# # Rebalancing of the layernorm prologue between GpSimd and VectorE, and of the first row block's score shift between VectorE and ScalarE

A Trainium2 kernel in raw Bass, reviewed for correctness before it was run.

## The reference

~~~python
import numpy as np
import jax
import jax.numpy as jnp
def _softmax(x, axis=-1):
    return jax.nn.softmax(x, axis=axis)
def _gelu(x):
    return jax.nn.gelu(x, approximate=True)
def _silu(x):
    return jax.nn.silu(x)
def _sigmoid(x):
    return jax.nn.sigmoid(x)
def _layernorm(x, axis=-1, eps=1e-05):
    m = jnp.mean(x, axis=axis, keepdims=True)
    v = jnp.var(x, axis=axis, keepdims=True)
    return (x - m) / jnp.sqrt(v + eps)
def _scatter_add(tgt, idx, src, axis=0):
    return tgt.at[idx].add(src)
def _segment_sum(src, seg, n):
    return jax.ops.segment_sum(src, seg, n)
kernel_name = 'mk_adj_preln_d1_adj_r2_953be4'
def setup_inputs(seed: int=0):
    np.random.seed(seed)
    _w = jnp.asarray
    def _rec_inputs():
        import jax
        import jax.numpy as jnp
        _gk = jax.random.key(seed)
        x = -0.0005207 + 1.001 * jax.random.normal(jax.random.fold_in(_gk, 1), (8192, 128), jnp.float32)
        _a = jax.random.bernoulli(jax.random.fold_in(_gk, 2), 0.00195312, (8192, 8192))
        adj = _a.astype(jnp.int32)
        return (x, adj)
    x, adj = _rec_inputs()
    def _L0_gnn_setup():
        import jax, jax.numpy as jnp
        import numpy as np
        ALPHA = 0.2
        key = jax.random.key(seed)
        k1, k2, k3, k4 = jax.random.split(key, 4)
        N, Fin, Fout = (4096, 128, 128)
        h = jax.random.normal(k1, (N, Fin), dtype=jnp.float32)
        adj = jax.random.randint(k2, (N, N), 0, 2, dtype=jnp.int32)
        wlim = np.sqrt(6.0 / (Fin + Fout)).astype(np.float32)
        W = jax.random.uniform(k3, (Fin, Fout), dtype=jnp.float32, minval=-wlim, maxval=wlim)
        alim = np.sqrt(6.0 / (2 * Fout + 1)).astype(np.float32)
        a = jax.random.uniform(k4, (2 * Fout, 1), dtype=jnp.float32, minval=-alim, maxval=alim)
        return {'h': h, 'adj': adj, 'W': W, 'a': a}
    _L0_gnn_all = _L0_gnn_setup()
    _L0_gnn_in = {k: v for k, v in _L0_gnn_all.items() if k in ('W', 'a')}
    del _L0_gnn_all
    return {'x': x, 'adj': adj, 'L0_gnn_W': _L0_gnn_in['W'], 'L0_gnn_a': _L0_gnn_in['a']}
def reference(x, adj, L0_gnn_W, L0_gnn_a):
    import jax
    import jax.numpy as jnp
    def _L0_gnn_ref(h, adj, W, a):
        import jax, jax.numpy as jnp
        import numpy as np
        ALPHA = 0.2
        Fout = W.shape[1]
        Wh = h @ W
        a1, a2 = (a[:Fout, 0], a[Fout:, 0])
        f1 = Wh @ a1
        f2 = Wh @ a2
        e = jax.nn.leaky_relu(f1[:, None] + f2[None, :], negative_slope=ALPHA)
        e = jnp.where(adj == 0, -jnp.inf, e)
        attention = jax.nn.softmax(e, axis=1)
        h_prime = attention @ Wh
        return h_prime
    h = jnp.maximum(_layernorm(x, axis=-1), 0.0)
    x = x + _L0_gnn_ref(h, adj, L0_gnn_W, L0_gnn_a)
    return x
_drawn_inputs = setup_inputs
def setup_inputs(seed=0):
    import zlib
    import numpy as np
    out = dict(_drawn_inputs(seed))
    spreads = {}
    factors = {}
    for name, (base, spread) in spreads.items():
        noise = np.random.default_rng([zlib.crc32(name.encode()), seed]).standard_normal(out[name].shape)
        drawn = base * np.exp(spread * noise) if base else spread * noise
        out[name] = jnp.asarray(drawn.astype(out[name].dtype))
    for name, factor in factors.items():
        out[name] = (out[name] * factor).astype(out[name].dtype)
    return out
~~~

## The kernel before

This version passed the check below.

~~~python
from contextlib import ExitStack
import concourse.bass as bass
from concourse import mybir
ALU = mybir.AluOpType
ACT = mybir.ActivationFunctionType
AX_X = mybir.AxisListType.X
F32 = mybir.dt.float32
F16 = mybir.dt.float16
BF16 = mybir.dt.bfloat16
F8 = mybir.dt.float8e5
I32 = mybir.dt.int32
P = 128
PACK = 4
BANK = 512
CHUNK = PACK * BANK
SLOPE = 0.2
EPS = 1e-5
LOW = 2048.0
TOP = 16384.0
NEG = 3.0e38
SCORE_SCALE = 256.0
ROUND = 12288.0
HALF = 2.0 ** -11
CLAMP = 4000.0
F2_LIMIT = 15.0
SPREAD_LIMIT = 14.0
WH_LIMITS = (2.0 ** -8, 2.0 ** 6)
def gat_kernel(nc, x, adj, W, a, out):
    N, D = x.shape
    Fo = W.shape[1]
    NB = N // P
    NQ = NB // PACK
    NC = N // CHUNK
    QC = CHUNK // (P * PACK)
    GC = PACK * NC
    TMP = 4
    NX = 4
    E1 = Fo + 1
    WC = Fo + 2
    assert D == P and Fo == P and N % CHUNK == 0 and 2 * WC * 2 == WC * 4
    with ExitStack() as ctx:
        def sb(name, shape, dt):
            return ctx.enter_context(nc.sbuf_tensor(name, shape, dt))
        def ps(name, shape, dt):
            return ctx.enter_context(nc.psum_tensor(name, shape, dt))
        def sem(name):
            return ctx.enter_context(nc.semaphore(name))
        x_sb = sb("x_sb", [P, NB, D], F32)
        wh = sb("wh", [P, NB, WC], F32)
        pos = wh.bitcast(F16)
        ht = sb("ht", [P, NB, WC], F32)
        neg = ht.bitcast(F16)
        f2row = sb("f2row", [P, N], F32)
        adj_sb = sb("adj_sb", [P, NC, CHUNK], I32)
        code = sb("code", [P, 4, CHUNK], F8)
        codet = sb("codet", [P, 2, CHUNK], BF16)
        mpos = sb("mpos", [P, 2, CHUNK], F16)
        mneg = sb("mneg", [P, 2, CHUNK], F16)
        ident = sb("ident", [P, P], F32)
        wx = sb("wx", [P, WC], F32)
        wt = sb("wt", [P, P], F32)
        a_sb = sb("a_sb", [P, 2], F32)
        mean = sb("mean", [P, NB], F32)
        rstd = sb("rstd", [P, NB], F32)
        small = sb("small", [P, 4, NB], F32)
        low = sb("low", [P, 1], F32)
        norms = sb("norms", [P, 1], F32)
        lim = sb("lim", [P, 3], F32)
        glim = sb("glim", [P, 3], F32)
        gs = sb("gs", [P, 8], F32)
        flag = sb("flag", [P, 1], I32)
        f1q = sb("f1q", [P, NB], F32)
        f1c = sb("f1c", [P, 2], F32)
        vu = sb("vu", [P, 2, NB], F32)
        U = sb("U", [P, NB], F32)
        V = sb("V", [P, NB], F32)
        Ul = sb("Ul", [P, NB], F32)
        Vl = sb("Vl", [P, NB], F32)
        num = sb("num", [P, 2, E1], F32)
        inv = sb("inv", [P, 2], F32)
        tmp = sb("tmp", [P, TMP, PACK, E1], F32)
        gm = sb("gm", [P, 6], F32)
        drop = mpos.bitcast(F32)
        score = mneg.bitcast(F32)
        probt = codet.bitcast(F32)
        acc = ps("acc", [P, 4, BANK], F32)
        stage = ps("stage", [P, 4, BANK], F32)
        s = {n: sem(n) for n in (
            "x_loaded0", "x_loaded1", "x_loaded2", "x_loaded3", "w_loaded", "a_loaded",
            "adj_loaded0", "adj_loaded1", "adj_loaded2", "adj_loaded3",
            "ident_zero", "ident_ready", "chunk_read", "rows_done", "out_stored",
            "dve_step", "act_step", "limits_ready", "limits_reduced", "flag_ready",
            "sqrt_ready", "var_ready", "rstd_ready", "xn_ready", "centred", "xn_late_ready", "xt_ready", "ht_ready", "whp_ready", "wh_ready",
            "rowp_ready", "row_ready", "wtp_ready", "wt_ready", "wap_ready", "wx_ready",
            "factors_ready", "norms_ready", "bound_ready", "row_even", "act_masks", "exps_ready", "exparg_ready", "scaled_ready", "high_ready", "pos_ready", "neg_ready",
            "f1_ready", "transposed", "evacuated", "masks_ready", "masks_used", "sums_ready", "first_term",
            "term_ready", "g_step", "g_shift", "g_probs", "g_tp", "g_t", "g_sums")}
        adj_loaded = [s[f"adj_loaded{c}"] for c in range(NC)]
        x_loaded = [s[f"x_loaded{c}"] for c in range(NX)]
        x_dram = x.rearrange("(q p s) d -> p q (s d)", p=P, s=PACK)
        out_dram = out.rearrange("(q p s) d -> p q (s d)", p=P, s=PACK)
        adj_dram = adj.rearrange("(q p s) (c k) -> q s c p k", p=P, s=PACK, k=CHUNK)
        xq = x_sb[:].rearrange("p (q s) d -> p q (s d)", s=PACK)
        XP = NQ // NX
        XH = NB // NX // 2
        htb = ht[:].rearrange("p t c -> p (t c)")[:, 0:N].rearrange("p (t k) -> p t k", k=P)
        xn = wh[:].rearrange("p t c -> p (t c)")[:, 0:N].rearrange("p (t k) -> p t k", k=P)
        squares = f2row[:, 0:P]
        stats = f2row[:, P:P + 6 * NB].rearrange("p (t k) -> p t k", k=6)
        f2q = f2row[:].rearrange("p (q k s) -> p q s k", k=P, s=PACK)
        dropv = drop[:].rearrange("p a b -> p (a b)")
        scorev = score[:].rearrange("p a b -> p (a b)")
        probtv = probt[:].rearrange("p a (b c) -> p (a b) c", c=BANK)
        expo = htb.rearrange("p t k -> p (t k)")
        expoq = expo.rearrange("p (q k s) -> p q s k", k=P, s=PACK)
        posv = pos[:].rearrange("p t (h c) -> p t h c", h=2)
        negv = neg[:].rearrange("p t (h c) -> p t h c", h=2)
        block = ctx.enter_context(nc.Block())
        @block.sync
        def _(sp):
            for k in range(2):
                sp.dma_start(xq[:, k * XP:(k + 1) * XP, :],
                             x_dram[:, k * XP:(k + 1) * XP, :]).then_inc(x_loaded[k], 16)
            sp.dma_start(wx[:, 0:Fo], W).then_inc(s["w_loaded"], 16)
            with nc.allow_non_contiguous_dma(reason="the 256 values of a, once"):
                sp.dma_start(a_sb[:], a.rearrange("(c f) o -> f (c o)", c=2)).then_inc(s["a_loaded"], 16)
            for k in range(2, NX):
                sp.dma_start(xq[:, k * XP:(k + 1) * XP, :],
                             x_dram[:, k * XP:(k + 1) * XP, :]).then_inc(x_loaded[k], 16)
            def load(q, r, c):
                sp.dma_start(adj_sb[:, c, :], adj_dram[q, r, c]).then_inc(adj_loaded[c], 16)
            for c in range(NC):
                load(0, 0, c)
            for r in range(1, PACK):
                for c in range(NC):
                    sp.wait_ge(s["chunk_read"], (r - 1) * NC + c + 1)
                    load(0, r, c)
            with sp.Fori(1, NQ) as q:
                for r in range(PACK):
                    for c in range(NC):
                        sp.wait_ge(s["chunk_read"], q * GC + (r - 1) * NC + c + 1)
                        load(q, r, c)
                    if r == 1:
                        sp.wait_ge(s["rows_done"], q * PACK)
                        sp.dma_start(out_dram[:, q - 1, :], xq[:, q - 1, :]).then_inc(s["out_stored"], 16)
            sp.wait_ge(s["rows_done"], NB)
            sp.dma_start(out_dram[:, NQ - 1, :], xq[:, NQ - 1, :]).then_inc(s["out_stored"], 16)
            sp.wait_ge(s["out_stored"], 16 * NQ)
        @block.gpsimd
        def _(pool):
            nc.gpsimd.memset(ident[:], 0.0).then_inc(s["ident_zero"], 1)
            pool.wait_ge(s["ident_zero"], 1)
            nc.gpsimd.affine_select(out=ident[:], in_=ident[:], compare_op=ALU.not_equal, fill=1.0, base=0,
                                    pattern=[[-1, P]], channel_multiplier=1).then_inc(s["ident_ready"], 1)
            for k in range(NX):
                sl = slice((2 * k + 1) * XH, (2 * k + 2) * XH)
                pool.wait_ge(s["rstd_ready"], k + 1)
                nc.gpsimd.tensor_tensor(xn[:, sl, :], x_sb[:, sl, :],
                                        mean[:, sl].unsqueeze(2).to_broadcast([P, XH, D]),
                                        ALU.subtract).then_inc(s["centred"], 1)
                pool.wait_ge(s["centred"], k + 1)
                nc.gpsimd.tensor_tensor(xn[:, sl, :], xn[:, sl, :],
                                        rstd[:, sl].unsqueeze(2).to_broadcast([P, XH, D]),
                                        ALU.mult).then_inc(s["xn_late_ready"], 1)
            pool.wait_ge(s["limits_ready"], 1)
            pool.wait_ge(s["bound_ready"], 1)
            nc.gpsimd.partition_all_reduce(glim[:], lim[:], P,
                                           bass.bass_isa.ReduceOp.max).then_inc(s["limits_reduced"], 1)
            pool.wait_ge(s["flag_ready"], 1)
            fast = pool.value_load(flag[0:1, 0:1], min_val=0, max_val=1)
            with pool.If(fast):
                pool.wait_ge(s["factors_ready"], 1)
                for q in range(NQ):
                    sl, h = slice(q * PACK, (q + 1) * PACK), q * 2 % TMP
                    if 2 * q >= TMP:
                        pool.wait_ge(s["pos_ready"], q - TMP // 2 + 1)
                    nc.gpsimd.tensor_tensor(tmp[:, h:h + 2], wh[:, sl, 0:E1].unsqueeze(1).to_broadcast([P, 2, PACK, E1]),
                                            vu[:, :, sl].unsqueeze(3).to_broadcast([P, 2, PACK, E1]),
                                            ALU.mult).then_inc(s["scaled_ready"], 1)
            with pool.Else():
                pass
        @block.tensor
        def _(pe):
            pe.wait_ge(s["ident_ready"], 1)
            pe.wait_ge(s["w_loaded"], 16)
            nc.tensor.transpose(acc[:, 0, 0:P], wx[:, 0:Fo], ident[:]).then_inc(s["wtp_ready"], 1)
            pe.wait_ge(s["wt_ready"], 1)
            pe.wait_ge(s["a_loaded"], 16)
            nc.tensor.matmul(acc[:, 1, 0:2], wt[:], a_sb[:], start=True, stop=True).then_inc(s["wap_ready"], 1)
            for q in range(NQ + 1):
                if q < NQ:
                    if q % XP < XP // 2:
                        pe.wait_ge(s["xn_ready"], q // XP * (XP // 2) + q % XP + 1)
                    else:
                        pe.wait_ge(s["xn_late_ready"], q // XP + 1)
                    if q >= 2:
                        pe.wait_ge(s["ht_ready"], q - 1)
                    for r in range(PACK):
                        mm = nc.tensor.transpose(stage[:, q % 2, r * P:(r + 1) * P], xn[:, q * PACK + r, :],
                                                 ident[:])
                    mm.then_inc(s["xt_ready"], 1)
                if q >= 1:
                    g = q - 1
                    if g == 0:
                        pe.wait_ge(s["wx_ready"], 1)
                    pe.wait_ge(s["ht_ready"], g + 1)
                    if g >= 2:
                        pe.wait_ge(s["wh_ready"], g - 1)
                    for r in range(PACK):
                        o = acc[:, 2 * (g % 2) + r // 2, (r % 2) * 256:(r % 2) * 256 + WC]
                        mm = nc.tensor.matmul(o, htb[:, g * PACK + r, :], wx[:], start=(r % 2 == 0),
                                              stop=(r % 2 == 1), skip_group_check=True)
                    mm.then_inc(s["whp_ready"], 1)
            def row(q, n):
                if n >= 4:
                    pe.wait_ge(s["row_ready"], n - 3)
                for r in range(PACK):
                    mm = nc.tensor.transpose(acc[:, n % 4, r * P:(r + 1) * P],
                                             wh[:, q * PACK + r, Fo + 1:WC].to_broadcast([P, P]), ident[:])
                mm.then_inc(s["rowp_ready"], 1)
            pe.wait_ge(s["wh_ready"], NQ)
            for q in range(NQ // 2):
                row(q, q)
            pe.wait_ge(s["flag_ready"], 1)
            fast = pe.value_load(flag[0:1, 0:1], min_val=0, max_val=1)
            def transposes(n, b, first=False):
                pe.wait_ge(s["chunk_read"], n + 1)
                if not (first and b < 4):
                    pe.wait_ge(s["evacuated"], n - 3)
                for k in range(QC):
                    mm = nc.tensor.transpose(stage[:, b % 4, k * P:(k + 1) * P],
                                             code[:, b % 4, :].bitcast(F32)[:, k * P:(k + 1) * P], ident[:])
                mm.then_inc(s["transposed"], 1)
            def products(n, b, rb, odd, first=False):
                pe.wait_ge(s["masks_ready"], n + 1)
                if b % 2:
                    pe.wait_ge(s["act_masks"], odd)
                c, parity = b % NC, (b // NC) % 2
                if first and b == 0:
                    pe.wait_ge(s["row_ready"], NQ)
                if c == 0 and not (first and b < 2 * NC):
                    pe.wait_ge(s["rows_done"], rb - 1)
                for k in range(QC):
                    for r in range(PACK):
                        t = (c * QC + k) * PACK + r
                        w = slice((r * QC + k) * P, (r * QC + k + 1) * P)
                        if first and rb == 0 and r == 0:
                            pe.wait_ge(s["neg_ready"], c * QC + k + 1)
                            pe.wait_ge(s["pos_ready"], c * QC + k + 1)
                        st, sp_ = (c == 0 and k == 0 and r == 0), (c == NC - 1 and k == QC - 1 and r == PACK - 1)
                        nc.tensor.matmul(acc[:, 2 * parity, 0:2 * E1], mpos[:, b % 2, w], posv[:, t, :, 0:E1],
                                         start=st, stop=sp_)
                        mm = nc.tensor.matmul(acc[:, 2 * parity + 1, 0:2 * E1], mneg[:, b % 2, w],
                                              negv[:, t, :, 0:E1], start=st, stop=sp_)
                mm.then_inc(s["masks_used"], 1)
            with pe.If(fast):
                for q in range(NQ // 2, NQ):
                    if q == NQ - QC:
                        transposes(0, 0, first=True)
                    row(q, q)
                for b in range(GC):
                    if b == NC - 1:
                        transposes(NC, NC, first=True)
                    products(b, b, b // NC, b // 2 + 1, first=True)
                    ahead = 1 if b < NC - 1 else 2
                    transposes(b + ahead, b + ahead, first=True)
                with pe.Fori(1, NQ - 1) as q:
                    for b in range(GC):
                        transposes(q * GC + b + 2, b + 2)
                        products(q * GC + b, b, q * PACK + b // NC, q * (GC // 2) + b // 2 + 1)
                for b in range(GC):
                    if b < GC - 2:
                        transposes((NQ - 1) * GC + b + 2, b + 2)
                    products((NQ - 1) * GC + b, b, (NQ - 1) * PACK + b // NC, (NQ - 1) * (GC // 2) + b // 2 + 1)
            with pe.Else():
                for q in range(NQ):
                    row(q, NQ // 2 + q)
                with pe.Fori(0, NB) as t:
                    pe.wait_ge(s["g_probs"], t + 1)
                    for q in range(NQ):
                        if q >= 4:
                            pe.wait_ge(s["g_t"], t * NQ + q - 3)
                        for r in range(PACK):
                            mm = nc.tensor.transpose(stage[:, q % 4, r * P:(r + 1) * P], expoq[:, q, r, :], ident[:])
                        mm.then_inc(s["g_tp"], 1)
                        pe.wait_ge(s["g_t"], t * NQ + q + 1)
                        for r in range(PACK):
                            mm = nc.tensor.matmul(acc[:, 0, 0:Fo], probtv[:, q % 4, r * P:(r + 1) * P],
                                                  wh[:, q * PACK + r, 0:Fo], start=(q == 0 and r == 0),
                                                  stop=(q == NQ - 1 and r == PACK - 1))
                    mm.then_inc(s["g_sums"], 1)
        @block.scalar
        def _(act):
            act.wait_ge(s["wtp_ready"], 1)
            nc.scalar.activation(wt[:], acc[:, 0, 0:P], ACT.Copy).then_inc(s["wt_ready"], 1)
            nc.scalar.activation(squares, acc[:, 0, 0:P], ACT.Square,
                                 accum_out=norms[:]).then_inc(s["norms_ready"], 1)
            act.wait_ge(s["norms_ready"], 1)
            nc.scalar.activation(lim[:, 2:3], norms[:], ACT.Sqrt, scale=1.01 * D).then_inc(s["bound_ready"], 1)
            def root(k):
                sl = slice(k * NB // NX, (k + 1) * NB // NX)
                act.wait_ge(s["var_ready"], k + 1)
                nc.scalar.activation(small[:, 1, sl], small[:, 0, sl], ACT.Sqrt).then_inc(s["sqrt_ready"], 1)
            root(0)
            for q in range(NQ + 1):
                if q % XP == 0 and q // XP + 1 < NX:
                    root(q // XP + 1)
                if q < NQ:
                    act.wait_ge(s["xt_ready"], q + 1)
                    nc.scalar.activation(htb[:, q * PACK:(q + 1) * PACK, :],
                                         stage[:, q % 2, :].rearrange("p (t k) -> p t k", k=P),
                                         ACT.Relu).then_inc(s["ht_ready"], 1)
                if q >= 1:
                    g = q - 1
                    act.wait_ge(s["whp_ready"], g + 1)
                    o = wh[:, g * PACK:(g + 1) * PACK, :].rearrange("p (b r) c -> p b r c", b=2)
                    i = acc[:, 2 * (g % 2):2 * (g % 2) + 2, :].rearrange("p b (r c) -> p b r c", r=2)[:, :, :, 0:WC]
                    for b in range(2):
                        mm = nc.scalar.activation(o[:, b], i[:, b], ACT.Copy)
                    mm.then_inc(s["wh_ready"], 1)
            def row(q, n, **how):
                act.wait_ge(s["rowp_ready"], n + 1)
                nc.scalar.activation(f2q[:, q], acc[:, n % 4, :].rearrange("p (s k) -> p s k", k=P), ACT.Copy,
                                     **how).then_inc(s["row_ready"], 1)
            for q in range(NQ // 2):
                row(q, q, scale=SCORE_SCALE, bias=ROUND)
            act.wait_ge(s["flag_ready"], 1)
            fast = act.value_load(flag[0:1, 0:1], min_val=0, max_val=1)
            with act.If(fast):
                act.wait_ge(s["exparg_ready"], 1)
                for k, o in enumerate((vu[:, 1], vu[:, 0], U[:], V[:])):
                    ins = nc.scalar.activation(o, small[:, k, :], ACT.Exp)
                ins.then_inc(s["exps_ready"], 1)
                def high_parts(k):
                    q, parts = k // 2, (negv, posv)[k % 2]
                    act.wait_ge(s["scaled_ready"], k // 2 + 1)
                    nc.scalar.activation(parts[:, q * PACK:(q + 1) * PACK, 0, 0:E1], tmp[:, k % TMP],
                                         ACT.Copy, scale=1.0 / LOW).then_inc(s["high_ready"], 1)
                def odd_masks(n, b):
                    return (n - b) // 2 + b // 2 + 1
                turned = act.alloc_register("transposed_count")
                masked = act.alloc_register("masks_ready_count")
                def evacuate(n, b, looped=False):
                    if looped or n >= 3:
                        if b % 2:
                            act.wait_ge(s["act_masks"], odd_masks(n, b) - 1)
                    if looped:
                        act.wait_ge(s["transposed"], turned)
                        act.wait_ge(s["masks_ready"], masked)
                        act.reg_add(turned, turned, 1)
                        act.reg_add(masked, masked, 1)
                    else:
                        act.wait_ge(s["transposed"], n + 1)
                        if n >= 2:
                            act.wait_ge(s["masks_ready"], n - 1)
                    nc.scalar.activation(
                        codet[:, b % 2, :].rearrange("p (s w) -> p s w", s=PACK),
                        stage[:, b % 4, :].bitcast(F8).rearrange("p (w s) -> p s w", s=PACK),
                        ACT.Sign).then_inc(s["evacuated"], 1)
                def act_mask(n, b, first=False):
                    act.wait_ge(s["evacuated"], n + 1)
                    if not (first and b < 2):
                        act.wait_ge(s["masks_used"], n - 1)
                    nc.scalar.activation(mneg[:, b % 2, :], codet[:, b % 2, :], ACT.Relu, scale=-1.0
                                         ).then_inc(s["act_masks"], 1)
                def first_term(rb, parity, t):
                    act.wait_ge(s["masks_used"], (rb + 1) * NC)
                    nc.scalar.activation(num[:, parity, :], acc[:, 2 * parity, 0:E1], ACT.Copy,
                                         scale=U[:, bass.ds(t, 1)]).then_inc(s["first_term"], 1)
                for c in range(NC):
                    for q in range(c * QC, (c + 1) * QC):
                        if q == c * QC + QC // 2:
                            evacuate(c, c)
                        if q < NQ // 4:
                            for k in (NQ // 2 + 2 * q, NQ // 2 + 2 * q + 1):
                                row(k, k, scale=SCORE_SCALE, bias=ROUND)
                        high_parts(2 * q)
                        high_parts(2 * q + 1)
                    if c % 2:
                        act_mask(c, c, first=c < 2)
                for b in range(NC, GC):
                    evacuate(b, b)
                    if b % NC == 1:
                        first_term(b // NC - 1, (b // NC - 1) % 2, b // NC - 1)
                    if b % 2:
                        act_mask(b, b)
                act.reg_mov(turned, GC + 1)
                act.reg_mov(masked, GC - 1)
                with act.Fori(1, NQ) as q:
                    for b in range(GC):
                        evacuate(q * GC + b, b, looped=True)
                        if b % NC == 1:
                            first_term(q * PACK + b // NC - 1, (b // NC - 1) % 2, q * PACK + b // NC - 1)
                        if b % 2:
                            act_mask(q * GC + b, b)
                first_term(NB - 1, (NB - 1) % 2, NB - 1)
            with act.Else():
                for q in range(NQ):
                    row(q, NQ // 2 + q)
                with act.Fori(0, NB) as t:
                    act.wait_ge(s["g_shift"], t + 1)
                    nc.scalar.activation(expo, expo, ACT.Exp, bias=gm[:, 1:2],
                                         accum_out=gm[:, 2:3]).then_inc(s["g_probs"], 1)
                    for q in range(NQ):
                        act.wait_ge(s["g_tp"], t * NQ + q + 1)
                        nc.scalar.activation(probtv[:, q % 4, :], stage[:, q % 4, :], ACT.Copy).then_inc(s["g_t"], 1)
        @block.vector
        def _(dve):
            steps = [0]
            def then(ins):
                steps[0] += 1
                ins.then_inc(s["dve_step"], 1)
                dve.wait_ge(s["dve_step"], steps[0])
            me, mo = stats[:, :, 1], stats[:, :, 4]
            def statistics(h):
                dve.wait_ge(x_loaded[h], 16)
                for t in range(h * NB // NX, (h + 1) * NB // NX):
                    ins = nc.vector.bn_stats(stats[:, t, :], x_sb[:, t, :])
                then(ins)
            def variance(h):
                sl = slice(h * NB // NX, (h + 1) * NB // NX)
                nc.vector.tensor_tensor(small[:, 0, sl], me[:, sl], mo[:, sl], ALU.subtract)
                nc.vector.tensor_tensor(small[:, 2, sl], stats[:, sl, 2], stats[:, sl, 5], ALU.add)
                then(nc.vector.tensor_tensor(mean[:, sl], me[:, sl], mo[:, sl], ALU.add))
                nc.vector.tensor_scalar(mean[:, sl], mean[:, sl], 0.5, None, ALU.mult)
                then(nc.vector.tensor_tensor(small[:, 1, sl], small[:, 0, sl], small[:, 0, sl], ALU.mult))
                then(nc.vector.tensor_scalar(small[:, 3, sl], small[:, 1, sl], 0.25, EPS, ALU.mult, ALU.add))
                nc.vector.scalar_tensor_tensor(out=small[:, 0, sl], in0=small[:, 2, sl], scalar=1.0 / D,
                                               in1=small[:, 3, sl], op0=ALU.mult, op1=ALU.add
                                               ).then_inc(s["var_ready"], 1)
            def normalise(h):
                sl = slice(h * NB // NX, (h + 1) * NB // NX)
                dve.wait_ge(s["sqrt_ready"], h + 1)
                then(nc.vector.reciprocal(rstd[:, sl], small[:, 1, sl]))
                then(nc.vector.tensor_tensor(small[:, 2, sl], rstd[:, sl], rstd[:, sl], ALU.mult))
                then(nc.vector.tensor_tensor(small[:, 3, sl], small[:, 2, sl], small[:, 0, sl], ALU.mult))
                then(nc.vector.tensor_scalar(small[:, 2, sl], small[:, 3, sl], -0.5, 1.5, ALU.mult, ALU.add))
                nc.vector.tensor_tensor(rstd[:, sl], rstd[:, sl], small[:, 2, sl], ALU.mult
                                        ).then_inc(s["rstd_ready"], 1)
                dve.wait_ge(s["rstd_ready"], h + 1)
                for t in range(2 * h * XH, (2 * h + 1) * XH):
                    ins = nc.vector.tensor_scalar(xn[:, t, :], x_sb[:, t, :], mean[:, t:t + 1],
                                                  rstd[:, t:t + 1], ALU.subtract, ALU.mult)
                    if t % PACK == PACK - 1:
                        ins.then_inc(s["xn_ready"], 1)
            statistics(0)
            variance(0)
            statistics(1)
            variance(1)
            dve.wait_ge(s["wap_ready"], 1)
            nc.vector.tensor_copy(wx[:, Fo:WC], acc[:, 1, 0:2]).then_inc(s["wx_ready"], 1)
            for h in range(NX):
                normalise(h)
                if h + 2 < NX:
                    statistics(h + 2)
                    variance(h + 2)
            f1, f2 = wh[:, :, Fo], wh[:, :, Fo + 1]
            dve.wait_ge(s["wh_ready"], NQ)
            nc.vector.reduce_max(lim[:, 0:1], f2, AX_X)
            then(nc.vector.tensor_reduce(low[:], f2, AX_X, ALU.min))
            nc.vector.tensor_scalar(lim[:, 1:2], low[:], -1.0, None, ALU.mult).then_inc(s["limits_ready"], 1)
            then(nc.vector.tensor_scalar(f1q[:], f1, SCORE_SCALE, None, ALU.mult))
            then(nc.vector.tensor_scalar(f1q[:], f1q[:], CLAMP, -CLAMP, ALU.min, ALU.max))
            then(nc.vector.tensor_scalar(f1q[:], f1q[:], ROUND, ROUND, ALU.add, ALU.subtract))
            then(nc.vector.tensor_scalar(f1q[:], f1q[:], HALF, None, ALU.add))
            dve.wait_ge(s["limits_reduced"], 1)
            F, nF, mW = glim[:, 0:1], glim[:, 1:2], glim[:, 2:3]
            then(nc.vector.tensor_scalar(gs[:, 0:1], F, nF, SPREAD_LIMIT, ALU.add, ALU.is_le))
            then(nc.vector.tensor_scalar(gs[:, 1:2], F, nF, F2_LIMIT, ALU.max, ALU.is_le))
            then(nc.vector.tensor_scalar(gs[:, 2:3], mW, WH_LIMITS[1], gs[:, 1:2], ALU.is_le, ALU.mult))
            then(nc.vector.tensor_scalar(gs[:, 3:4], mW, WH_LIMITS[0], gs[:, 2:3], ALU.is_ge, ALU.mult))
            nc.vector.tensor_scalar(flag[:], gs[:, 3:4], gs[:, 0:1], None, ALU.mult).then_inc(s["flag_ready"], 1)
            dve.wait_ge(s["flag_ready"], 1)
            fast = dve.value_load(flag[0:1, 0:1], min_val=0, max_val=1)
            with dve.If(fast):
                def row_chunk(c):
                    sl = slice(c * CHUNK, (c + 1) * CHUNK)
                    dve.wait_ge(s["row_ready"], (c + 1) * QC)
                    nc.vector.tensor_scalar(f2row[:, sl], f2row[:, sl], ROUND, None, ALU.subtract
                                            ).then_inc(s["row_even"], 1)
                def f1_column(t, rb):
                    nc.vector.tensor_copy(f1c[:, rb % 2:rb % 2 + 1], f1q[:, bass.ds(t, 1)]
                                          ).then_inc(s["f1_ready"], 1)
                nc.vector.tensor_scalar(small[:, 0, :], f2, F, None, ALU.subtract)
                then(nc.vector.tensor_scalar(Ul[:], f1, F, None, ALU.add))
                nc.vector.tensor_scalar(small[:, 1, :], small[:, 0, :], SLOPE, None, ALU.mult)
                nc.vector.tensor_scalar(small[:, 2, :], Ul[:], 0.0, 1.0 - SLOPE, ALU.min, ALU.mult)
                nc.vector.tensor_scalar(small[:, 3, :], Ul[:], 0.0, -(1.0 - SLOPE), ALU.max, ALU.mult
                                        ).then_inc(s["exparg_ready"], 1)
                dve.wait_ge(s["exparg_ready"], 1)
                then(nc.vector.memset(wh[:, :, Fo:E1], 1.0))
                then(nc.vector.tensor_scalar(gs[:, 4:5], mW, 1.0, None, ALU.max))
                then(nc.vector.reciprocal(gs[:, 5:6], gs[:, 4:5]))
                then(nc.vector.tensor_scalar(gs[:, 6:7], gs[:, 5:6], TOP * LOW, None, ALU.mult))
                row_chunk(0)
                f1_column(0, 0)
                dve.wait_ge(s["exps_ready"], 1)
                nc.vector.tensor_scalar(vu[:], vu[:], gs[:, 6:7], None, ALU.mult).then_inc(s["factors_ready"], 1)
                nc.vector.tensor_scalar(Ul[:], U[:], 1.0 / LOW, None, ALU.mult)
                nc.vector.tensor_scalar(Vl[:], V[:], 1.0 / LOW, None, ALU.mult)
                def low_parts(q):
                    sl = slice(q * PACK, (q + 1) * PACK)
                    for k, parts, done in ((2 * q, negv, "neg_ready"), (2 * q + 1, posv, "pos_ready")):
                        dve.wait_ge(s["high_ready"], k + 1)
                        nc.vector.scalar_tensor_tensor(out=parts[:, sl, 1, 0:E1], in0=parts[:, sl, 0, 0:E1],
                                                       scalar=-LOW, in1=tmp[:, k % TMP], op0=ALU.mult,
                                                       op1=ALU.add).then_inc(s[done], 1)
                turned = dve.alloc_register("transposed_count")
                def codes(n, b, t, first=False, last=False, final=False):
                    c, rb = b % NC, b // NC
                    dve.wait_ge(adj_loaded[c], 16 * (t + 1))
                    if first and b < NC:
                        dve.wait_ge(s["row_even"], c + 1)
                    if c == 0:
                        dve.wait_ge(s["f1_ready"], t + 1)
                    if first or last:
                        if not (first and b < 4):
                            dve.wait_ge(s["transposed"], n - 3)
                    else:
                        dve.wait_ge(s["transposed"], turned)
                        dve.reg_add(turned, turned, 1)
                    nc.vector.scalar_tensor_tensor(out=code[:, b % 4, :], in0=f2row[:, c * CHUNK:(c + 1) * CHUNK],
                                                   scalar=f1c[:, rb % 2:rb % 2 + 1], in1=adj_sb[:, c, :],
                                                   op0=ALU.add, op1=ALU.mult, saturate=False
                                                   ).then_inc(s["chunk_read"], 1)
                    if c == NC - 2 and not final:
                        f1_column(t + 1, rb + 1)
                def masks(n, b, first=False):
                    dve.wait_ge(s["evacuated"], n + 1)
                    if not first:
                        dve.wait_ge(s["masks_used"], n - 1)
                    ins = nc.vector.tensor_scalar(mpos[:, b % 2, :], codet[:, b % 2, :], 0.0, None, ALU.max)
                    if b % 2 == 0:
                        ins = nc.vector.tensor_scalar(mneg[:, b % 2, :], codet[:, b % 2, :], -1.0, 0.0,
                                                      ALU.mult, ALU.max)
                    ins.then_inc(s["masks_ready"], 1)
                def finish(step, rb, parity):
                    r, t = num[:, parity, :], rb
                    if step == 0:
                        dve.wait_ge(s["first_term"], rb + 1)
                        ins = nc.vector.scalar_tensor_tensor(out=r, in0=acc[:, 2 * parity, E1:2 * E1],
                                                             scalar=Ul[:, bass.ds(t, 1)], in1=r,
                                                             op0=ALU.mult, op1=ALU.add)
                    else:
                        dve.wait_ge(s["term_ready"], 4 * rb + step)
                    if step in (1, 2):
                        f, o = ((V, 0), (Vl, E1))[step - 1]
                        ins = nc.vector.scalar_tensor_tensor(out=r, in0=acc[:, 2 * parity + 1, o:o + E1],
                                                             scalar=f[:, bass.ds(t, 1)], in1=r,
                                                             op0=ALU.mult, op1=ALU.add)
                    if step == 3:
                        ins = nc.vector.reciprocal(inv[:, parity:parity + 1], num[:, parity, Fo:E1])
                    if step < 4:
                        ins.then_inc(s["term_ready"], 1)
                    else:
                        xt = x_sb[:, bass.ds(t, 1), :].rearrange("p o d -> p (o d)")
                        nc.vector.scalar_tensor_tensor(out=xt, in0=num[:, parity, 0:Fo],
                                                       scalar=inv[:, parity:parity + 1], in1=xt,
                                                       op0=ALU.mult, op1=ALU.add).then_inc(s["rows_done"], 1)
                def chunk(n, b, base, first=False, ahead=True, last=False, lead=3):
                    rb = b // NC
                    masks(n, b)
                    if b % NC >= 1:
                        finish(2 * (b % NC) - 2, base + rb - 1, (rb - 1) % 2)
                    if ahead:
                        codes(n + lead, b + lead, base + (b + lead) // NC, first, last, last and b + lead >= GC - NC)
                    if 1 <= b % NC <= 2:
                        finish(2 * (b % NC) - 1, base + rb - 1, (rb - 1) % 2)
                for c in range(NC):
                    if c >= 1:
                        row_chunk(c)
                    codes(c, c, 0, first=True)
                    for q in range(c * QC, (c + 1) * QC):
                        if q == NQ - QC // 2:
                            codes(NC, NC, 1, first=True)
                        low_parts(q)
                    masks(c, c, first=c < 2)
                codes(NC + 1, NC + 1, 1, first=True)
                for b in range(NC, GC):
                    chunk(b, b, 0, first=True, lead=2 if b < 2 * NC else 3)
                    if b == 2 * NC - 1:
                        codes(b + 3, b + 3, (b + 3) // NC, first=True)
                dve.reg_mov(turned, GC)
                with dve.Fori(1, NQ - 1) as q:
                    for b in range(GC):
                        chunk(q * GC + b, b, q * PACK)
                for b in range(GC):
                    chunk((NQ - 1) * GC + b, b, (NQ - 1) * PACK, ahead=b < GC - 3, last=True)
                for st in range(5):
                    finish(st, NB - 1, (NB - 1) % 2)
            with dve.Else():
                dve.wait_ge(s["row_ready"], NQ // 2 + NQ)
                GS = 3 * NC + 5
                with dve.Fori(0, NB) as t:
                    f1t = wh[:, bass.ds(t, 1), Fo:E1].rearrange("p o c -> p (o c)")
                    for c in range(NC):
                        sl = slice(c * CHUNK, (c + 1) * CHUNK)
                        dve.wait_ge(adj_loaded[c], 16 * (t + 1))
                        nc.vector.tensor_scalar(dropv, adj_sb[:, c, :], 1.0, NEG, ALU.subtract, ALU.mult
                                                ).then_inc(s["chunk_read"], 1)
                        nc.vector.tensor_scalar(scorev, f2row[:, sl], f1t, None, ALU.add).then_inc(s["g_step"], 1)
                        dve.wait_ge(s["g_step"], t * GS + 3 * c + 1)
                        nc.vector.scalar_tensor_tensor(out=scorev, in0=scorev, scalar=SLOPE, in1=scorev,
                                                       op0=ALU.mult, op1=ALU.max).then_inc(s["g_step"], 1)
                        dve.wait_ge(s["g_step"], t * GS + 3 * c + 2)
                        dve.wait_ge(s["chunk_read"], t * NC + c + 1)
                        nc.vector.tensor_tensor(expo[:, sl], scorev, dropv, ALU.add).then_inc(s["g_step"], 1)
                        dve.wait_ge(s["g_step"], t * GS + 3 * c + 3)
                    nc.vector.reduce_max(gm[:, 0:1], expo, AX_X).then_inc(s["g_step"], 1)
                    dve.wait_ge(s["g_step"], t * GS + 3 * NC + 1)
                    nc.vector.tensor_scalar(gm[:, 1:2], gm[:, 0:1], -1.0, None, ALU.mult).then_inc(s["g_shift"], 1)
                    nc.vector.tensor_scalar(gm[:, 3:4], gm[:, 0:1], -NEG / 2, None, ALU.is_gt
                                            ).then_inc(s["g_step"], 1)
                    dve.wait_ge(s["g_step"], t * GS + 3 * NC + 2)
                    dve.wait_ge(s["g_sums"], t + 1)
                    nc.vector.tensor_tensor(gm[:, 4:5], gm[:, 2:3], gm[:, 3:4], ALU.mult).then_inc(s["g_step"], 1)
                    dve.wait_ge(s["g_step"], t * GS + 3 * NC + 3)
                    nc.vector.reciprocal(gm[:, 5:6], gm[:, 4:5]).then_inc(s["g_step"], 1)
                    nc.vector.tensor_scalar(num[:, 0, 0:Fo], acc[:, 0, 0:Fo], gm[:, 3:4], None, ALU.mult
                                            ).then_inc(s["g_step"], 1)
                    dve.wait_ge(s["g_step"], t * GS + 3 * NC + 5)
                    xt = x_sb[:, bass.ds(t, 1), :].rearrange("p o d -> p (o d)")
                    nc.vector.scalar_tensor_tensor(out=xt, in0=num[:, 0, 0:Fo], scalar=gm[:, 5:6], in1=xt,
                                                   op0=ALU.mult, op1=ALU.add).then_inc(s["rows_done"], 1)
_INS = ["x", "adj", "L0_gnn_W", "L0_gnn_a"]
def kernel(**inputs):
    import numpy as _np
    import concourse.bacc as _bacc
    from concourse import mybir as _mybir
    from concourse.bass_utils import run_bass_kernel_spmd as _run
    nc = _bacc.Bacc("TRN2", target_bir_lowering=False, num_devices=1)
    arrays, args = {}, []
    for name in _INS:
        v = _np.ascontiguousarray(inputs[name])
        arrays[f"in_{name}_dram"] = v
        args.append(nc.dram_tensor(f"in_{name}_dram", v.shape, _mybir.dt.from_np(v.dtype), kind="ExternalInput").ap())
    shape = inputs["x"].shape
    args.append(nc.dram_tensor("out_0_dram", shape, _mybir.dt.float32, kind="ExternalOutput").ap())
    gat_kernel(nc, *args)
    r = _run(nc, [arrays], core_ids=[0])
    return r.results[0]["out_0_dram"]
~~~

## The change

The version takes work off VectorE before and during the first row block. GpSimd now normalises three of every four row groups of x, signalling after each group, so that TensorE can start on a group as soon as it is ready. ScalarE subtracts the rounding constant from the last two chunks of the f2 row, in slots where it would otherwise wait. VectorE shifts only the first two chunks, and issues each chunk's masks one group earlier so that TensorE gets them sooner.

~~~diff
--- before.py
+++ after.py
@@ -91,9 +91,9 @@
             "ident_zero", "ident_ready", "chunk_read", "rows_done", "out_stored",
             "dve_step", "act_step", "limits_ready", "limits_reduced", "flag_ready",
             "sqrt_ready", "var_ready", "rstd_ready", "xn_ready", "centred", "xn_late_ready", "xt_ready", "ht_ready", "whp_ready", "wh_ready",
             "rowp_ready", "row_ready", "wtp_ready", "wt_ready", "wap_ready", "wx_ready",
-            "factors_ready", "norms_ready", "bound_ready", "row_even", "act_masks", "exps_ready", "exparg_ready", "scaled_ready", "high_ready", "pos_ready", "neg_ready",
+            "factors_ready", "norms_ready", "bound_ready", "row_even", "row_even_act", "act_masks", "exps_ready", "exparg_ready", "scaled_ready", "high_ready", "pos_ready", "neg_ready",
             "f1_ready", "transposed", "evacuated", "masks_ready", "masks_used", "sums_ready", "first_term",
             "term_ready", "g_step", "g_shift", "g_probs", "g_tp", "g_t", "g_sums")}
         adj_loaded = [s[f"adj_loaded{c}"] for c in range(NC)]
         x_loaded = [s[f"x_loaded{c}"] for c in range(NX)]
@@ -101,9 +101,10 @@
         out_dram = out.rearrange("(q p s) d -> p q (s d)", p=P, s=PACK)
         adj_dram = adj.rearrange("(q p s) (c k) -> q s c p k", p=P, s=PACK, k=CHUNK)
         xq = x_sb[:].rearrange("p (q s) d -> p q (s d)", s=PACK)
         XP = NQ // NX
-        XH = NB // NX // 2
+        def late(g):
+            return g - g // XP
         htb = ht[:].rearrange("p t c -> p (t c)")[:, 0:N].rearrange("p (t k) -> p t k", k=P)
         xn = wh[:].rearrange("p t c -> p (t c)")[:, 0:N].rearrange("p (t k) -> p t k", k=P)
         squares = f2row[:, 0:P]
         stats = f2row[:, P:P + 6 * NB].rearrange("p (t k) -> p t k", k=6)
@@ -151,17 +152,19 @@
             nc.gpsimd.memset(ident[:], 0.0).then_inc(s["ident_zero"], 1)
             pool.wait_ge(s["ident_zero"], 1)
             nc.gpsimd.affine_select(out=ident[:], in_=ident[:], compare_op=ALU.not_equal, fill=1.0, base=0,
                                     pattern=[[-1, P]], channel_multiplier=1).then_inc(s["ident_ready"], 1)
-            for k in range(NX):
-                sl = slice((2 * k + 1) * XH, (2 * k + 2) * XH)
+            for g in range(NQ):
+                k, sl = g // XP, slice(g * PACK, (g + 1) * PACK)
+                if g % XP == 0:
+                    continue
                 pool.wait_ge(s["rstd_ready"], k + 1)
                 nc.gpsimd.tensor_tensor(xn[:, sl, :], x_sb[:, sl, :],
-                                        mean[:, sl].unsqueeze(2).to_broadcast([P, XH, D]),
+                                        mean[:, sl].unsqueeze(2).to_broadcast([P, PACK, D]),
                                         ALU.subtract).then_inc(s["centred"], 1)
-                pool.wait_ge(s["centred"], k + 1)
+                pool.wait_ge(s["centred"], late(g))
                 nc.gpsimd.tensor_tensor(xn[:, sl, :], xn[:, sl, :],
-                                        rstd[:, sl].unsqueeze(2).to_broadcast([P, XH, D]),
+                                        rstd[:, sl].unsqueeze(2).to_broadcast([P, PACK, D]),
                                         ALU.mult).then_inc(s["xn_late_ready"], 1)
             pool.wait_ge(s["limits_ready"], 1)
             pool.wait_ge(s["bound_ready"], 1)
             nc.gpsimd.partition_all_reduce(glim[:], lim[:], P,
@@ -188,12 +191,12 @@
             pe.wait_ge(s["a_loaded"], 16)
             nc.tensor.matmul(acc[:, 1, 0:2], wt[:], a_sb[:], start=True, stop=True).then_inc(s["wap_ready"], 1)
             for q in range(NQ + 1):
                 if q < NQ:
-                    if q % XP < XP // 2:
-                        pe.wait_ge(s["xn_ready"], q // XP * (XP // 2) + q % XP + 1)
+                    if q % XP == 0:
+                        pe.wait_ge(s["xn_ready"], q // XP + 1)
                     else:
-                        pe.wait_ge(s["xn_late_ready"], q // XP + 1)
+                        pe.wait_ge(s["xn_late_ready"], late(q))
                     if q >= 2:
                         pe.wait_ge(s["ht_ready"], q - 1)
                     for r in range(PACK):
                         mm = nc.tensor.transpose(stage[:, q % 2, r * P:(r + 1) * P], xn[:, q * PACK + r, :],
@@ -377,8 +380,13 @@
                         high_parts(2 * q)
                         high_parts(2 * q + 1)
                     if c % 2:
                         act_mask(c, c, first=c < 2)
+                    if 1 <= c < NC - 1:
+                        sl = slice((c + 1) * CHUNK, (c + 2) * CHUNK)
+                        act.wait_ge(s["row_ready"], NQ)
+                        nc.scalar.activation(f2row[:, sl], f2row[:, sl], ACT.Copy, bias=-ROUND
+                                             ).then_inc(s["row_even_act"], 1)
                 for b in range(NC, GC):
                     evacuate(b, b)
                     if b % NC == 1:
                         first_term(b // NC - 1, (b // NC - 1) % 2, b // NC - 1)
@@ -437,9 +445,9 @@
                 then(nc.vector.tensor_scalar(small[:, 2, sl], small[:, 3, sl], -0.5, 1.5, ALU.mult, ALU.add))
                 nc.vector.tensor_tensor(rstd[:, sl], rstd[:, sl], small[:, 2, sl], ALU.mult
                                         ).then_inc(s["rstd_ready"], 1)
                 dve.wait_ge(s["rstd_ready"], h + 1)
-                for t in range(2 * h * XH, (2 * h + 1) * XH):
+                for t in range(h * NB // NX, h * NB // NX + PACK):
                     ins = nc.vector.tensor_scalar(xn[:, t, :], x_sb[:, t, :], mean[:, t:t + 1],
                                                   rstd[:, t:t + 1], ALU.subtract, ALU.mult)
                     if t % PACK == PACK - 1:
                         ins.then_inc(s["xn_ready"], 1)
@@ -509,9 +517,12 @@
                 def codes(n, b, t, first=False, last=False, final=False):
                     c, rb = b % NC, b // NC
                     dve.wait_ge(adj_loaded[c], 16 * (t + 1))
                     if first and b < NC:
-                        dve.wait_ge(s["row_even"], c + 1)
+                        if c < 2:
+                            dve.wait_ge(s["row_even"], c + 1)
+                        else:
+                            dve.wait_ge(s["row_even_act"], c - 1)
                     if c == 0:
                         dve.wait_ge(s["f1_ready"], t + 1)
                     if first or last:
                         if not (first and b < 4):
@@ -566,16 +577,18 @@
                         codes(n + lead, b + lead, base + (b + lead) // NC, first, last, last and b + lead >= GC - NC)
                     if 1 <= b % NC <= 2:
                         finish(2 * (b % NC) - 1, base + rb - 1, (rb - 1) % 2)
                 for c in range(NC):
-                    if c >= 1:
-                        row_chunk(c)
                     codes(c, c, 0, first=True)
                     for q in range(c * QC, (c + 1) * QC):
-                        if q == NQ - QC // 2:
-                            codes(NC, NC, 1, first=True)
+                        if q == c * QC + QC - 2:
+                            if c == 0:
+                                row_chunk(1)
+                            if c == NC - 1:
+                                codes(NC, NC, 1, first=True)
+                        if q == c * QC + QC - 1:
+                            masks(c, c, first=c < 2)
                         low_parts(q)
-                    masks(c, c, first=c < 2)
                 codes(NC + 1, NC + 1, 1, first=True)
                 for b in range(NC, GC):
                     chunk(b, b, 0, first=True, lead=2 if b < 2 * NC else 3)
                     if b == 2 * NC - 1:
~~~

## The check

The check is the build for the chip, then a run in the instruction-level simulator with its race detector on. The run must end, and the outputs must be finite and agree with the reference within bounds. The ways it can end:

A. it passes
B. a data race: two accesses to the same memory (SBUF, PSUM or DRAM) that nothing orders, a PSUM bank conflict among them
C. a semaphore race: a wait that different increments can meet, or an increment or clear that is not ordered with a wait and can change what the wait sees
D. deadlock or hang: instructions wait on each other for ever, whether the build finds the cycle, the simulator stops, or the run times out
E. NaN or inf turns up in an output or on the way
F. wrong values: finite, but they differ from the reference by more than the check allows
G. a read of memory that was never written or still holds another tile's data, or an access out of bounds
H. the build refuses the kernel: no space, an operand or instruction that the hardware rules do not allow, or a check of the builder such as low-precision accumulation
I. the chip stops the program with an error

## The review, before the run

The sizes are NB=64, NQ=16, NC=4, QC=4, GC=16 and XP=4.

**Normalisation counts.** Pool skips `g % XP == 0` and increments `centred` and `xn_late_ready` once for each other group. `late(g) = g - g // XP` gives 1,2,3 for g=1..3, 4,5,6 for 5..7, 7,8,9 for 9..11 and 10,11,12 for 13..15. That is exactly the running count, ending at 12 increments. VectorE's loop `range(h * NB // NX, h * NB // NX + PACK)` covers tiles 16h..16h+3, which is group 4h, with one `xn_ready` each. TensorE waits for `q // XP + 1`. Every group has one writer and one matching wait. `XH` has no remaining use.

**xn shares bytes with wh.** ScalarE's write of wh group g covers elements 520g..520g+519. It reaches at most 8(g+1) elements into xn group g+1. It waits for `whp_ready` g+1, and TensorE raises that after its transposes of group g+1, which waited for that group's writer. The finer Pool signalling keeps this order. `mean` and `rstd` slices are covered by `rstd_ready` k+1, and the in-place multiply by `centred`.

**f2row chunks 2 and 3.** ScalarE writes them through `row`, then in place after `act.wait_ge(s["row_ready"], NQ)`. All 16 row increments precede this point: 8 before the branch and 8 during c=0. The trips c=1 and c=2 shift chunks 2 and 3. VectorE's `codes` waits for `row_even_act` at c-1, which is 1 for chunk 2 and 2 for chunk 3. `row_chunk(0)` and `row_chunk(1)` give `row_even` 1 and 2. No chunk is shifted twice or missed. Later trips read f2row on VectorE after these waits. The stats and squares aliases lie in chunk 0.

**Deadlock.** This deserves the least trust, because `masks(c)` now stands before the last `low_parts` of its chunk, and `codes(2)` and `codes(3)` wait on ScalarE.
- `masks(0)` needs `evacuated` 1. ScalarE issues that at q=2, after `transposed` 1, which needs only `codes(0)`. `low_parts(3)` follows, and `products(0)` can finish.
- `codes(2)` needs ScalarE to end c=1, so `high_parts(15)`. Pool's q=7 for that needs `pos_ready` 6, from `low_parts(5)`, which is earlier on VectorE. `evacuate(1)` needs `transposes(1)`, which needs `products(0)` and `codes(1)`; both are earlier.
- `masks(2)` before `low_parts(11)` needs `evacuated` 3 and `masks_used` 1. `transposes(2)` follows `products(1)`, which needs `low_parts(7)`, `masks(1)` and `act_mask(1)`; all are done.
- `codes(3)` needs ScalarE to end c=2. Pool's q=11 needs `pos_ready` 10, which `low_parts(9)` provides.
- `masks(3)` before `low_parts(15)` needs `evacuated` 4 and `masks_used` 2. `transposes(3)` needs `products(2)`, hence `low_parts(11)`, and `codes(3)`. `codes(4)` at q=14 needs `transposed` 1, `f1_ready` 2 and `adj_loaded[0]` at 32, all available.

Every wait points to earlier work, so there is no cycle.

**Reused buffers.** mpos and mneg slot 0 are rewritten by `masks(2)` after `masks_used` 1, and mpos slot 1 by `masks(3)` after 2. codet is still held by `masks_ready` n-1, plus `act_masks` for odd chunks. `low_parts` touches neither, so the swap with `masks` adds no dependency. tmp slots remain held by `pos_ready`. The `row` transposes that read wh column Fo+1 for groups 8..15 finish before `low_parts(8)`, because `high_ready` 17 follows those rows on ScalarE. PSUM waits for stage and acc are unchanged.

**Numerics.** Row values lie between 8192 and 16384 on a 2^-10 grid, so subtracting 12288 is exact. The Trainium skill's page on ScalarE activation LUTs describes the affine as one fused multiply-add with a single rounding; scale 1 and bias -12288 add no error. Pool's subtract-then-multiply matches the VectorE form.

**Build.** `ACT.Copy` with a float bias is already used by `row`. One semaphore is added and no memory. The general branch is not edited.

Chances: A 93%, B 2%, C 1%, D 2%, E 0.3%, F 0.7%, G 0.3%, H 0.6%, I 0.1%.

Forecast: A

## The result

The version passed the check.

## Which parts matter

Each of these was run through the same check:

- the change without its part at lines 381 to 381 (from `for b in range(NC, GC):`) of the kernel before: deadlocked ("DeadlockException: Deadlock detected! / simulate(): machine quiescent with 27 timeline(s) still parked — deadlock: /   core 0 I-3110: parked on SemWait { wait: SyncWait { sync_type: semaphore, id: 149, ant_name: Some("transposed"), wait_mode: sem_ge_imm, wait_value: Some(3), wait_reg: None }, receive_overhead_ns: 4 }")
- the change without its part at lines 513 to 577 (from `dve.wait_ge(s["row_even"], c + 1)`) of the kernel before: failed with a data race ("RaceCondition: Single-core race (core 0) / READ(f2row) without proper synchronization with prior op WRITE(f2row) which is Activation instruction #95, but this READ is only synchronized with Activation instructions through #93. / Prior Instruction I-3102 : ACT Activation wait:S[row_ready]>=16 out=[dt.float32@f2row_set+4096:[[8192, 128], [1, 2048]]] in=[dt.float32@f2row_set+4096:[[8192, 128], [1, 2048]], -12288, 1, 0] func=ActivationFunctionType.Copy  update:S[row_even_act]++1")

## Why

The new handoff is f2row chunks 2 and 3. ScalarE writes them and VectorE reads them.

**ScalarE's own order.** The in-place shift follows `act.wait_ge(s["row_ready"], NQ)`, so all 16 `row` writes have completed. Eight come before the branch. Eight come in trip c=0, where q=0..3 gives k=8..15.

**Across to VectorE.** The shift ends in `.then_inc(s["row_even_act"], 1)`, once in trip c=1 for chunk 2 and once in trip c=2 for chunk 3. `codes` waits with `dve.wait_ge(s["row_even_act"], c - 1)`, which is 1 and then 2. `row_chunk(0)` and `row_chunk(1)` supply `row_even` 1 and 2. Each chunk is shifted exactly once.

Two runs decide that both halves are needed.
- **Without the ScalarE shift**, the kernel deadlocked, with a wait parked on `transposed` at 3. VectorE stands at `codes(2)`, at the head of its trip c=2. TensorE's `transposes(2)` comes after `products(1)`, and ScalarE's `evacuate(2)` comes in its own trip c=2. ScalarE waits for `transposed` 3, TensorE for `chunk_read` 3, and VectorE for `row_even_act` 1, which nothing raises. The only other wait for that value, in `codes(6)`, lies beyond the point where VectorE is stuck.
- **Without the VectorE part**, the race detector reported a read of f2row against ScalarE's shift at element 4096, which is chunk 2. The read was ordered only through Activation #93, while the shift is #95. This fits the count: `low_parts(7)` waits for `high_parts(15)`, and only `act_mask(1)` stands between that and the shift. In this variant VectorE also shifts chunks 2 and 3 again, so the values would be wrong as well. The run stopped at the race, so that is not run.

**Placement of the shift.** Chunk c+1 is shifted at the end of ScalarE's trip c. Shifting chunk c at the end of its own trip would close a cycle. `codes(2)` would wait for a shift placed after `evacuate(2)`, and `evacuate(2)` needs `codes(2)`. Not run.

**Earlier masks.** `masks(c)` now precedes `low_parts(4c+3)`. It needs `evacuate(c)`, which needs `transposes(c)`. For c≥1 that follows `products(c-1)`, whose last `pos_ready` is 4c, raised by `low_parts(4c-1)`. That is earlier on VectorE. On ScalarE, `evacuate(c)` follows `high_parts` of group 4c+1. Pool's turn for that group needs `pos_ready` 4c, so again only earlier work is needed.

**Normalisation counts.** `late(g)` runs 1..12 over the groups that Pool handles, matching 12 increments of `centred` and of `xn_late_ready`. VectorE writes group 4h and raises `xn_ready` once. A slip such as leaving TensorE at the old `q // XP + 1` for `xn_late_ready` would let it transpose groups not yet written. Not run.

**xn under wh.** wh group g ends at element 520(g+1), so it reaches 8(g+1) elements into xn group g+1. ScalarE writes it only after `whp_ready` g+1. TensorE raises that after transposing group g+1, which had waited for that group's writer.

**Numbers.** On the fast branch |f2| is at most 15, so row values lie between 8448 and 16128. Subtracting 12288 there is exact in fp32.

The evidence leaves some things open. The VectorE part was removed as a block, so no run separates the wait in `codes` from the dropped `row_chunk` calls or from the moved masks. No run removes the Pool and TensorE parts. They rest on the counts above and on the pass of the whole.

## On a chip

The pass does not show that the rebalancing saves time on a chip; nothing shown measures that. The exactness of ScalarE's shift there rests on the Trainium skill's page "ScalarE: Activation LUTs", which gives scale and bias as one fused multiply-add with a single rounding, measured on trn2. It also needs `ACT.Copy` to return that sum unchanged, which the page does not state. No chip run of this kernel is shown.

## The review in hindsight

The forecast was right. The deciding steps were the f2row count and the deadlock walk. The review put `row_even_act` at "1 for chunk 2 and 2 for chunk 3" against one increment in each of ScalarE's trips c=1 and c=2, and concluded that "No chunk is shifted twice or missed". The two partial runs broke this handoff. With no ScalarE shift, and so no increment, the kernel deadlocked. With the VectorE part left out as a block, the new wait among it, it raced.

The walk also asked, for each new wait, which `low_parts` the other engines needed, and found them all earlier on VectorE: `low_parts(5)` behind `codes(2)`, and `low_parts(9)` behind `codes(3)`. That rules out the cycle a reader would fear from moving the masks and handing work to ScalarE. The check of xn against wh, with 8(g+1) elements of overlap, is correct too.

No real flaw was found in the argument. One phrase is loose: `transposed` 1 "needs only `codes(0)`", although on TensorE `transposes(0)` also stands behind `row(8)` to `row(11)`, which wait for `row_ready` 5 to 8, all raised before the branch. The general claim "Every wait points to earlier work" is supported by the listed cases, each of which can be checked from the printed loops.

## What to carry to other kernels

When a step on a shared buffer moves to another engine, check at least four things together: the new engine's wait for earlier accesses to the buffer, the new increment, the reader's wait on it, and the removal of the old step. Here, leaving out the moved step with its increment gave a deadlock, and leaving out the reader's side gave a race. For the new wait, list what the signalling engine, and each engine it waits on in turn, must finish first, and confirm that none of it lies behind the waiter in the waiter's own order.
